# A change to a kernel

A Trainium2 kernel in raw Bass. Each change is traced through the code before it is run; then its result is given, and at the end why.

## The kernel

This version passes the check below. Parts that the changes do not touch are left out, as marked.

~~~python
from contextlib import ExitStack
import concourse.bass as bass
from concourse import mybir
ALU = mybir.AluOpType
ACT = mybir.ActivationFunctionType
AX_X = mybir.AxisListType.X
F32 = mybir.dt.float32
F32R = mybir.dt.float32r
U32 = mybir.dt.uint32
I32 = mybir.dt.int32
P = 128
BANK = 512
QUAD = 32
QUADS = P // QUAD
EPS = 1e-5
# ... lines 16 to 30 left out
    def cut(self, *shape):
        n = 1
        for d in shape:
            n *= d
        piece = self.tensor[:, self.at:self.at + n]
        self.at += n
        assert self.at <= self.width, (self.at, self.width)
        if len(shape) == 1:
            return piece
        names = "abcd"[:len(shape)]
        return piece.rearrange(f"p ({' '.join(names)}) -> p {' '.join(names)}",
                               **dict(zip(names, shape)))
def build(nc, x, attn_w, Wq, Wk, Wv, Wo, out_w, mlp_w, Wgate, Wup, Wdown, w_gate, w_up, w_down, out):
    batches, tokens, D = x.shape
    HD = Wq.shape[1]
    H = HD // P
    KD = D // P
# ... lines 48 to 54 left out
    CH = BANK // P
    TB = CH * P
    HALVES = tokens // TB
    BLOCKS = batches * HALVES
    STEPS = HALVES * H
# ... lines 60 to 66 left out
    x_blocks = x.rearrange("b (s c p) d -> (b s) p c d", p=P, c=CH)
# ... lines 68 to 70 left out
    kept_xq, kept_h2 = (nc.dram_tensor(name, (BLOCKS, QUADS, P, KD * CH * QUAD), F32).ap()
                        for name in ("kept_xq", "kept_h2"))
    kept_h4 = nc.dram_tensor("kept_h4", (2, QUADS, P, T4 * QUAD), F32).ap()
    PIECE_OF = ((1, 0), (1, 1), (0, 0), (0, 1), (2, 0), (2, 1))
    PIECE4 = (N4, N4, N4, N4, T4 // 2 * D, T4 // 2 * D)
    kept_w4 = [nc.dram_tensor(f"kept_w4_{m}", (P, PIECE4[m]), F32).ap() for m in range(len(PIECE_OF))]
    ctx = ExitStack()
    with ctx:
        def sb(name, shape, dt):
            return ctx.enter_context(nc.sbuf_tensor(name, shape, dt))
        def sem(name):
            return ctx.enter_context(nc.semaphore(name))
# ... lines 83 to 105 left out
        ident = sb("ident", [P, P], F32)
        causal = sb("causal", [P, 1, P], F32)
        nw_attn = sb("nw_attn", [P, KD], F32)
        nw_mlp = sb("nw_mlp", [P, KD], F32)
        nw_out = sb("nw_out", [P, 1], F32)
        eps = sb("eps", [P, 1], F32)
        warm = sb("warm", [P, 1], F32)
        WORK = 17500
        work = sb("work", [P, WORK], F32)
        one = Arena(work, WORK)
        x_in = one.cut(CH, D)
        v_sb = one.cut(2, CH, BANK)
        xn = one.cut(2, CH, D)
# ... lines 119 to 124 stand in the diff
        attn = one.cut(CH, P)
        oT = one.cut(CH, P)
        squares = one.cut(CH, P)
        squares16 = squares.rearrange("p c n -> p (c n)").bitcast(mybir.dt.bfloat16)\
            .rearrange("p (c d) -> p c d", c=CH)
        x2 = one.cut(CH, ROW)
        x2_end = one.at
        state = one.cut(CH - 1, P)
        carry = one.cut(H, P)
        assert one.at - not_yet >= 2 * WCOLS
        v_at = CH * D
        raw_w = [work[:, at:at + WCOLS].rearrange("p (k n) -> p k n", k=KD)
                 for at in (v_at, v_at + WCOLS, not_yet)]
# ... lines 138 to 144 stand in the diff
        down4_at = one.at
        w4_tile = one.cut(max(PIECE4))
        w4_scale = one.cut(3, max(PIECE4) // FP4_GROUP)
        grid_x = x_in.rearrange("p c d -> p (c d)")
        h_flat = h_sb.rearrange("p c d -> p (c d)")
        assert one.at - down4_at >= N4P and max(PIECE4) <= CH * D
        leaving = one.cut(QUADS, 2, CH * QUAD)
# ... lines 152 to 171 left out
        raw_gate4 = two.cut(KD, N4)
# ... lines 173 to 177 left out
        xq_in = two.cut(CH * D)
# ... lines 179 to 200 left out
        ps = ctx.enter_context(nc.psum_tensor("ps", [P, 8, BANK], F32))
        s_const = sem("s_const")
        def split_product(pe, out_ap, weight, activation, kinds, first, last, skip=False):
            for n, (wp, ap) in enumerate(PRODUCTS):
# ... lines 205 to 210 left out
        B_Q, B_K, B_V, B_SCORE, B_STATE, B_O, B_Y = 0, 1, 2, 3, 4, 5, 6
        B_TURN = B_V
# ... lines 213 to 219 stand in the diff
        w_parts = [(1, 0, FIRST), (0, 0, FIRST), (2, 0, BANK), (1, FIRST, HD), (0, FIRST, HD), (2, BANK, HD), (3, 0, D)]
        W_OUT = 6
        projections = ((Wq, wq), (Wk, wk), (Wv, wv), (Wo, wo))
        w_loaded = [sem(f"weight_part{i}_loaded") for i in range(len(w_parts))]
        w_hi, w_ready = sem("weight_hi_done"), sem("weight_ready")
        gu_loaded, gu_hi, gu_ready = sem("wgate_up_loaded"), sem("wgate_up_hi"), sem("wgate_up_ready")
# ... lines 226 to 234 stand in the diff
        k_done, k_ready = sem("k_done"), sem("k_ready")
        v_done, v_ready = sem("v_done"), sem("v_ready")
# ... lines 237 to 241 left out
        o_done, o_sq_ready, o_root_ready = sem("o_done"), sem("o_sq_ready"), sem("o_root_ready")
# ... lines 243 to 245 left out
        y_done, x2_summed, x2_sq_ready = sem("y_done"), sem("x2_summed"), sem("x2_sq_ready")
# ... lines 247 to 249 left out
        def updates(j):
            return CH if j < H else CH - 1
# ... lines 252 to 258 stand in the diff
        TMP, YY = 10, 11
        NEWTON = 4
        QUANTIZE = 9
        PIECES = len(PIECE_OF)
        B_GATE, B_UP, B_MLP, B_GATE4, B_UP4, B_TURN4, B_OUT4 = 0, 1, 2, 4, 5, 6, 7
        wdown_loaded, wdown_hi, wdown_ready = sem("wdown_loaded"), sem("wdown_hi"), sem("wdown_ready")
        w4_loaded, down4_loaded = sem("w_gate4_loaded"), sem("w_down4_loaded")
        w4_hi, w4_ready = sem("w4_hi"), sem("w4_ready")
        xq_loaded, h2_loaded, xb_loaded = sem("xq_loaded"), sem("h2_loaded"), sem("xb_loaded")
# ... lines 268 to 296 left out
                return ((B_GATE, B_SCORE), (B_GATE4, B_UP4))[e]
            return B_GATE4, UP4_BANKS[e]
# ... lines 299 to 313 stand in the diff
                    if not again:
                        sp.wait_ge(leaving_clear, 1)
# ... lines 316 to 319 left out
                    if o is not None:
                        sp.wait_ge(o_norm_ready, o)
                    sp.dma_start(moved.rearrange("b p x -> p b x"), leaving.rearrange("p b i x -> p b (i x)"))\
# ... lines 323 to 331 left out
                def attention_transfers(b, j, first, final):
                    t0, n0 = b * STEPS, b * HALVES
# ... lines 334 to 338 left out
                    if h == 0:
                        sp.wait_ge(gu_ready, n + 1)
                        if n:
                            sp.wait_ge(xq_stored, 16 * n)
                        else:
                            sp.wait_ge(h_turned, KD)
# ... lines 345 to 350 left out
                    if h == CH and 3 <= n <= PIECES:
                        sp.wait_ge(piece_ready, n)
                        sp.dma_start(kept_w4[n - 1], h_flat[:, 0:PIECE4[n - 1]]).then_inc(piece_stored, 16)
                    if h == (CH if n == BLOCKS - 1 else H - 1):
                        if n + 2 < BLOCKS:
                            sp.wait_ge(x_rounded, n + 1)
# ... lines 357 to 362 stand in the diff
                          .then_inc(h2_stored, 16)
                    if h in (CH + 1, CH + 2) and n < PIECES:
# ... lines 365 to 378 stand in the diff
                        sp.dma_start(raw_down4[0], kept_w4[4]).then_inc(down4_loaded, 16)
                        sp.wait_ge(h2_turned, BLOCKS)
                        sp.dma_start(raw_down4[1], kept_w4[5]).then_inc(down4_loaded, 16)
# ... lines 382 to 398 left out
                def load_turned(to, quads, done_sem):
                    for q in range(QUADS):
                        sp.dma_start(in_quads(to)[q * QUAD:(q + 1) * QUAD],
                                     quads[q].rearrange("(b p) x -> p b x", b=QUADS)).then_inc(done_sem, 16)
# ... lines 403 to 412 left out
                sp.wait_ge(o_done, batches * STEPS)
# ... lines 414 to 433 left out
                for n in range(BLOCKS):
                    exchange4(n * CH)
                    if n == 0:
                        sp.wait_ge(wdown_ready, 2)
                        sp.dma_start(xb, x_blocks[0]).then_inc(xb_loaded, 16)
                    if n == 2:
                        sp.wait_ge(h2_turned, BLOCKS + 1)
                        sp.dma_start(kept_h2[BLOCKS - 1].rearrange("a p x -> p a x"),
                                     leaving.rearrange("p a i x -> p a (i x)")).then_inc(h2_stored, 16)
# ... lines 443 to 445 left out
                    else:
                        sp.wait_ge(res_ready, n)
                        sp.dma_start(out_blocks[n - 1], res).then_inc(out_stored, 16)
                        sp.dma_start(xb, x_blocks[n]).then_inc(xb_loaded, 16)
# ... lines 450 to 472 left out
            def _(pool):
                pool.memset(ident[:, :], 0.0).then_inc(s_const, 1)
                pool.memset(causal[:, :, :], 1.0).then_inc(s_const, 1)
                pool.memset(eps[:, :], EPS).then_inc(s_const, 1)
                pool.memset(leaving[:, :, 1, :], 0.0).then_inc(leaving_clear, 1)
                pool.wait_ge(s_const, 3)
                pool.affine_select(out=ident[:, :], in_=ident[:, :], compare_op=ALU.not_equal, fill=1.0,
                                   base=0, pattern=[[-1, P]], channel_multiplier=1).then_inc(s_const, 1)
                pool.affine_select(out=causal[:, :, :], in_=causal[:, :, :], compare_op=ALU.is_ge, fill=0.0,
                                   base=0, pattern=[[0, 1], [1, P]], channel_multiplier=-1).then_inc(s_const, 1)
# ... lines 483 to 485 left out
                pool.memset(x2, 0.0).then_inc(x2_summed, 1)
                pool.sem_inc(product_ready, 1)
                for n in range(BLOCKS - 1):
                    pool.wait_ge(sum_read, n + 2)
                    for c in range(CH):
                        pool.wait_ge(g4_ready, n * CH + c + 2)
                        pool.tensor_tensor(res[:, c, :], res[:, c, :], g4[:, c, :], ALU.mult).then_inc(product_ready, 1)
# ... lines 493 to 498 left out
            def _(pe):
                def turn_h(k):
# ... lines 501 to 503 left out
                    done.then_inc(h_turned, 1)
                def project(w, bank, h, parity, done_sem):
# ... lines 506 to 528 left out
                    if h == H - 1:
                        done.then_inc(y_done, 1)
                pe.wait_ge(leaving_clear, 1)
# ... lines 532 to 548 stand in the diff
                    for wp in (HI, LO):
                        pe.matmul(ps[:, B_K, :], wk[:, wp, k, 0:P], hT[:, 0, HI, k, :], start=k == 0 and wp == HI,
                                  stop=False)
# ... lines 552 to 563 left out
                def gate_up4(n, c, halves=(0, 1), networks=(0, 1)):
                    for e in halves:
# ... lines 566 to 568 left out
                        for w, bank, done_sem in [both[i] for i in networks]:
# ... lines 570 to 574 left out
                            elif n == 0 and c == 0:
                                if e:
                                    pe.wait_ge(o_norm_ready, batches * STEPS)
                            elif n == 0 and c == 1:
                                pe.wait_ge(h4_ready, 2)
                                pe.wait_ge(x2_summed, BLOCKS + 1)
# ... lines 581 to 588 left out
                def score_and_project(b, j, final):
                    t0, n0 = b * STEPS, b * HALVES
# ... lines 591 to 593 left out
                    ahead = not (final and s == HALVES - 1)
# ... lines 595 to 600 left out
                    if h == CH and ahead:
                        pe.wait_ge(hT_ready, (n0 + s) * KD + 2 * KD)
# ... lines 603 to 613 left out
                    pe.wait_ge(v_ready, min(CH, STEPS - j) + t0 + j if final else t0 + j + CH)
                    if ahead or h < CH:
                        values(*((1, h, s) if h < CH else (0, h - CH, 1 - s)))
                def attend(b, j, first, final):
                    t0, n0 = b * STEPS, b * HALVES
                    h, s = j % H, j // H
                    ahead = not (final and s == HALVES - 1)
# ... lines 621 to 623 left out
                        pe.wait_ge(state_ready, b * UPDATES + updates_before(j))
                    for c in range(updates(j)):
                        done = pe.matmul(ps[:, B_STATE, c * P:(c + 1) * P], k_tok[:, c, :],
# ... lines 627 to 633 stand in the diff
                        turn_h(1)
                    pe.wait_ge(attn_ready, t0 + j + 1)
                    if not first or j:
                        pe.wait_ge(o_norm_ready, t0 + j)
                    for c in range(CH):
                        pe.matmul(ps[:, B_O, c * P:(c + 1) * P], attn[:, c, :], v_sb[:, half, c, hv:hv + P],
                                  start=c == 0, stop=s == 0 and c == 0, skip_group_check=True)
                    for c in range(0 if s else 1, CH):
                        before = carry[:, h, :] if c == 0 else state[:, c - 1, :]
# ... lines 643 to 646 left out
                    done.then_inc(o_done, 1)
                    if not first or j >= LAG:
                        if (j - LAG) % H == 0:
                            pe.wait_ge(w_ready, len(w_parts))
                            pe.wait_ge(x2_summed, n0 + s + 1)
# ... lines 652 to 737 left out
                pe.wait_ge(attn_ready, batches * STEPS)
# ... lines 739 to 770 left out
            @block.scalar
            def _(act):
# ... lines 773 to 779 stand in the diff
                    done.then_inc(h_ready, 1)
                def turned_hi(k, parity, value, banks=H_BANKS):
                    act.wait_ge(h_turned, value)
                    act.activation(hT[:, parity, HI, k, :], ps[:, banks[k], :], ACT.Copy,
# ... lines 784 to 790 stand in the diff
                def copy_k(value):
                    act.wait_ge(k_done, value)
                    act.activation(kT, ps[:, B_K, :], ACT.Copy).then_inc(k_ready, 1)
                def permute_k():
                    act.activation(k_perm,
                                   ps[:, B_K, :].rearrange("p (c b t) -> p c b t", b=QUADS, t=QUAD), ACT.Copy)\
                       .then_inc(k_perm_ready, 1)
                def copy_v(value, half, c, bank=B_V):
                    act.wait_ge(v_done, value)
                    act.activation(v_sb[:, half, c, :], ps[:, bank, :], ACT.Copy).then_inc(v_ready, 1)
                def o_hi(value):
                    act.wait_ge(oT_ready, value)
                    act.activation(onT[:, HI, :], oT.rearrange("p c n -> p (c n)"), ACT.Copy).then_inc(onT_hi, 1)
                def last_o_hi(value):
                    act.wait_ge(o_turned, value)
                    act.activation(onT[:, HI, :], ps[:, B_TURN, :], ACT.Copy).then_inc(onT_hi, 1)
                def o_root(value):
                    act.wait_ge(o_done, value)
# ... lines 809 to 817 left out
                def first_state(value, before):
# ... lines 819 to 821 left out
                    act.wait_ge(state_ready, before)
                    act.activation(state[:, 0, :], ps[:, B_STATE, 0:P], ACT.Copy).then_inc(state_ready, 1)
                def x2_squares(value):
                    act.wait_ge(x2_summed, value)
# ... lines 826 to 833 left out
                def normed_h2(value, to):
                    act.wait_ge(x2_ready, value)
                    if value <= BLOCKS:
                        act.wait_ge(xn_ready, min(value + 1, BLOCKS))
                        if value == BLOCKS:
                            act.wait_ge(x_rounded, BLOCKS)
                    else:
                        act.wait_ge(w4_ready, PIECES)
# ... lines 842 to 844 left out
                def xT_hi_of(n, turns):
                    for r in turns:
                        to, loaded, src, read = (xqT, xq_loaded, xq_in, (up4_done, n * 2 * CH)) if r < KD else \
                                                (h2T, h2_loaded, h2_in, (up_done, n * FT))
                        k = r % KD
                        if k == 0:
                            act.wait_ge(loaded, 16 * QUADS * (n + 1))
                            if n:
                                act.wait_ge(*read)
                            elif r == 0:
                                act.wait_ge(k_done, batches * STEPS)
                        act.activation(as_tokens(to[:, HI, k, :]), landed(src, k), ACT.Copy)\
                           .then_inc(xT_hi, 1)
                def weights4_hi(m, turned_piece):
# ... lines 859 to 862 left out
                    act.activation(to, turned_piece, ACT.Copy).then_inc(w4_hi, 1)
                def weight_hi(i):
                    n, c0, c1 = w_parts[i]
                    act.wait_ge(w_loaded[i], 16)
                    scale = nw_out[:, 0:1] if n == 3 else 1.0
                    act.activation(projections[n][1][:, HI, :, c0:c1], raw_w[n][:, :, c0:c1], ACT.Copy, scale=scale)\
                       .then_inc(w_hi, 1)
                def wgate_up_hi(b, s):
                    act.wait_ge(gu_loaded, 32 * (b * HALVES + s) + 32)
# ... lines 872 to 894 stand in the diff
                for i in range(4, len(w_parts)):
                    weight_hi(i)
# ... lines 897 to 900 left out
                def attention(b, j, first, final):
                    t0, n0 = b * STEPS, b * HALVES
                    h, s = j % H, j // H
                    last = j == STEPS - 1
                    ahead = not (final and s == HALVES - 1)
                    if final and last:
                        act.wait_ge(k_turned, 1)
                        act.wait_ge(ds_done, t0 + j)
                        act.activation(k_tok, chunks(ps[:, B_K, :]), ACT.Copy).then_inc(k_tok_ready, 1)
# ... lines 910 to 934 left out
                    if final and j == STEPS - LAG:
                        act.wait_ge(w4_loaded, 16 * KD)
                        act.wait_ge(k_tok_ready, t0 + j + 1)
                        act.wait_ge(oT_ready, t0 + j - 1)
                        for k in range(KD):
                            weights4_hi(2 + k, raw_gate4[:, k, :])
                        xT_hi_of(0, range(KD))
                    if final and last:
                        act.wait_ge(down4_loaded, 32)
                        act.wait_ge(q_done, batches * STEPS)
                        for k in range(2):
# ... lines 946 to 953 stand in the diff
                    attention(0, j, True, False)
                for b in range(batches - 1):
                    for j in range(ROLL, STEPS):
# ... lines 957 to 959 left out
                for j in range(ROLL, STEPS):
# ... lines 961 to 968 left out
                def hmT_hi(n, f):
                    act.wait_ge(hm_ready, n * FT + f + 1)
                    act.activation(hmT[:, f % 2, HI, :], hm, ACT.Copy).then_inc(hm_hi, 1)
# ... lines 972 to 992 left out
                act.sem_inc(g4_ready, 1)
# ... lines 994 to 997 left out
                def wdown_hi_of(i):
# ... lines 999 to 1001 left out
                    act.activation(wdown[:, HI, part, :], raw_wdown[:, part, :], ACT.Copy).then_inc(wdown_hi, 1)
# ... lines 1003 to 1042 left out
            def _(dve):
                def settled(ins, mine):
                    ins.then_inc(dve1, 1)
                    dve.wait_ge(dve1, mine.next())
                def inverse_root(arg, rt, to, mine, arg_ready=None):
                    y, u = small[:, YY, :], small[:, TMP, :]
                    settled(dve.reciprocal(y, small[:, rt, :]), mine)
                    settled(dve.tensor_tensor(u, y, y, ALU.mult), mine)
                    if arg_ready is not None:
# ... lines 1052 to 1087 stand in the diff
                                             hT[:, parity, HI, k, :].bitcast(F32), ALU.mult, ALU.subtract)\
                       .then_inc(hT_ready, 1)
                def o_lo(value):
                    dve.wait_ge(onT_hi, value)
                    dve.tensor_tensor(onT[:, LO, :], oT.rearrange("p c n -> p (c n)"), onT[:, HI, :].bitcast(F32),
                                      ALU.subtract).then_inc(onT_ready, 1)
                def last_o_lo(value):
                    dve.wait_ge(onT_hi, value)
                    dve.tensor_tensor(onT[:, LO, :], ps[:, B_TURN, :], onT[:, HI, :].bitcast(F32), ALU.subtract)\
                       .then_inc(onT_ready, 1)
                def residual(parity, value):
                    dve.wait_ge(y_done, value)
                    dve.wait_ge(x2_stored, value * 16)
                    dve.tensor_tensor(x2[:, :, 0:D], ps[:, B_Y:B_Y + 2, :].rearrange("p a (c d) -> p (a c) d", d=D),
                                      xn[:, parity, :, :], ALU.add).then_inc(x2_summed, 1)
                def x2_factor(value, mine):
# ... lines 1104 to 1106 left out
                    dve.sem_inc(x2_ready, 1)
# ... lines 1108 to 1117 left out
                def wgate_up_lo(b, s):
                    dve.wait_ge(gu_hi, b * HALVES + s + 1)
                    hi, lo = (r_gate_up[:, part, :, s, b * PIECE:(b + 1) * PIECE] for part in (HI, LO))
                    dve.scalar_tensor_tensor(lo, gu_piece, nw_mlp[:, s:s + 1], hi.bitcast(F32),
                                             ALU.mult, ALU.subtract).then_inc(gu_ready, 1)
# ... lines 1123 to 1135 left out
                def fp4_grid(data, g, mine):
                    settled(dve.tensor_scalar(g.bitcast(U32), data.bitcast(U32), EXPONENT, None, ALU.bitwise_and), mine)
                    settled(dve.tensor_scalar(g, g, 1.0, 1.5 * 2.0 ** 22, ALU.max, ALU.mult), mine)
                def fp4_add(data, g, mine, op=ALU.add):
                    settled(dve.tensor_tensor(data, data, g, op), mine)
                def fp4_scaled(data, scale):
                    return dve.tensor_tensor(groups_of(data), groups_of(data), wide(scale[:, 1, :]), ALU.mult)
                def turn_blocks(to, data, done_sem):
                    for k in range(KD):
# ... lines 1145 to 1162 stand in the diff
                def early_extras(b, j, mine):
                    h, s = j % H, j // H
                    n = b * HALVES + s
                    ahead, rounds_piece, final = n < BLOCKS - 1, 1 <= n <= PIECES, n == BLOCKS - 1
                    x_of_block = xn[:, s, :, :].rearrange("p c d -> p (c d)")
                    if rounds_piece:
                        piece, scale, grid_w = w4_of(n - 1)
                    if h == 0 and rounds_piece:
# ... lines 1171 to 1177 stand in the diff
                        x2_factor(n + 1, mine)
                    if h == 3 and rounds_piece:
                        fp4_add(piece, grid_w, mine, ALU.subtract)
# ... lines 1181 to 1185 left out
                    if h == CH + 1:
# ... lines 1187 to 1189 left out
                        elif rounds_piece:
                            dve.wait_ge(piece_stored, 16 * (n - KD))
# ... lines 1192 to 1206 left out
                def late_extras(b, j, mine):
                    h, s = j % H, j // H
                    n = b * HALVES + s
                    ahead, rounds_piece, final = n < BLOCKS - 1, 1 <= n <= PIECES, n == BLOCKS - 1
                    x_of_block = xn[:, s, :, :].rearrange("p c d -> p (c d)")
# ... lines 1212 to 1218 stand in the diff
                        fp4_scales(x_of_block, xq_new, x_scale, mine)
                    if h == 1:
                        wgate_up_lo(b, s)
                    if h == 1 and rounds_piece:
# ... lines 1223 to 1229 stand in the diff
                    if h == CH - 1 and rounds_piece:
                        settled(fp4_scaled(piece, scale), mine)
# ... lines 1232 to 1242 left out
                    if h == CH + 1 and final:
                        dve.wait_ge(xq_stored, 16 * n + 16)
# ... lines 1245 to 1249 left out
                    if h == CH + 3 and n < PIECES:
                        piece, scale, grid_w = w4_of(n)
# ... lines 1252 to 1254 left out
                def weights4_lo(m, turned_piece):
# ... lines 1256 to 1260 left out
                    if m < PIECES - 1:
                        dve.tensor_tensor(lo, turned_piece, hi.bitcast(F32), ALU.subtract).then_inc(w4_ready, 1)
# ... lines 1263 to 1267 left out
                    dve.tensor_scalar(lo[high, last, :].rearrange("p (o n) -> p o n", n=P),
                                      ident[high, :].rearrange("p (o n) -> p o n", o=1)
                                      .to_broadcast([P - REST4, D // P, P]), 0.0, None, ALU.mult)
                    dve.tensor_tensor(hi[high, last, :], turned_piece[high, last, :], hi[high, last, :].bitcast(F32),
                                      ALU.subtract).then_inc(w4_ready, 1)
                def turn_o():
                    dve.transpose(oT.rearrange("p c (a d) -> p c a d", a=QUADS), o_landed).then_inc(oT_ready, 1)
# ... lines 1275 to 1281 stand in the diff
                    n = n0 + s
                    ahead = not (final and s == HALVES - 1)
# ... lines 1284 to 1286 left out
                    if not (final and j == STEPS - 1):
# ... lines 1288 to 1300 left out
                    for c in range(updates(j)):
                        to = state[:, c, :] if c < CH - 1 else carry[:, h, :]
                        share = ps[:, B_STATE, c * P:(c + 1) * P]
                        if last is not None:
                            if c:
                                dve.wait_ge(state_ready, b * UPDATES + updates_before(j) + c)
                            dve.tensor_tensor(to, share, last, ALU.add).then_inc(state_ready, 1)
# ... lines 1308 to 1316 left out
                    if final and j >= PLAIN:
# ... lines 1318 to 1321 left out
                        dve.tensor_tensor(o_plain, ps[:, B_O, :].rearrange("p (c n) -> p c n", c=CH),
                                          factor.rearrange("p (c n) -> p c n", n=1).to_broadcast([P, CH, P]),
                                          ALU.mult).then_inc(o_norm_ready, 1)
                    else:
                        dve.wait_ge(moved_out, 16 * (t0 + j + 2))
                        dve.tensor_tensor(o_perm, ps[:, B_O, :].rearrange("p (c a d) -> p c a d", c=CH, a=QUADS),
                                          factor.rearrange("p (c a d) -> p c a d", a=1, d=1)
                                          .to_broadcast([P, CH, QUADS, QUAD]), ALU.mult).then_inc(o_norm_ready, 1)
# ... lines 1330 to 1361 left out
                def quantize_add(data):
                    dve.tensor_tensor(data, data, grid4, ALU.add).then_inc(dve2, 1)
# ... lines 1364 to 1381 left out
                def mlp_product(n, f):
                    dve.wait_ge(up_done, n * FT + f + 1)
                    dve.wait_ge(s_gate_ready, n * FT + f + 1)
                    dve.tensor_tensor(hm, ps[:, B_UP, :], s_gate, ALU.mult).then_inc(hm_ready, 1)
# ... lines 1386 to 1389 left out
                def product4(n, c, e):
# ... lines 1391 to 1393 left out
                    dve.tensor_tensor(h4[:, c % 2, e * HALF4:(e + 1) * HALF4], ps[:, banks4(n, c, e)[1], 0:HALF4],
                                      s_gate4[:, e, :], ALU.mult).then_inc(h4_ready, 1)
                def hq_lo(m):
                    dve.wait_ge(hq_hi, m + 1)
                    landing, to = hq_homes(m)
                    dve.tensor_tensor(to[:, LO, :, :].rearrange("p f (a t) -> p f a t", t=QUAD), turned4_sb(landing),
                                      to[:, HI, :, :].rearrange("p f (a t) -> p f a t", t=QUAD).bitcast(F32),
                                      ALU.subtract).then_inc(hqT_ready, 1)
                def last_hq_lo():
                    for i, (bank, f0, f1) in enumerate(((B_TURN4, 0, FIRST4), (B_OUT4, FIRST4, T4))):
                        dve.wait_ge(hq_hi, LAST4 + i + 1)
                        dve.tensor_tensor(hqT[:, LO, f0:f1, :],
                                          ps[:, bank, 0:(f1 - f0) * P].rearrange("p (f n) -> p f n", n=P),
                                          hqT[:, HI, f0:f1, :].bitcast(F32), ALU.subtract).then_inc(hqT_ready, 1)
                dve.sem_inc(sum_read, 1)
                dve.sem_inc(out_stored, 16)
# ... lines 1410 to 1414 left out
                def wdown_lo(i):
                    dve.wait_ge(wdown_hi, i + 1)
                    part = slice(i * FT // 2, (i + 1) * FT // 2)
                    dve.tensor_tensor(wdown[:, LO, part, :], raw_wdown[:, part, :], wdown[:, HI, part, :].bitcast(F32),
                                      ALU.subtract).then_inc(wdown_ready, 1)
                DVE_BLOCK = CH * (SCALE_STEPS + ROUND_STEPS)
                def networks(n, final):
                    mine = Tally(n * DVE_BLOCK)
                    for c in range(CH):
# ... lines 1424 to 1456 left out
                        if (n, c) == (2, 0):
                            dve.wait_ge(h2_ready, BLOCKS + 1)
                            dve.wait_ge(o_turned, STEPS - PLAIN - 1)
# ... lines 1460 to 1509 left out
~~~

## The check

Each version is built for the chip and then run in the instruction-level simulator with its race detector on. The run must end, and the outputs must be finite and agree with the reference within bounds. A version can fail by a data race, a semaphore race, a deadlock, NaN or inf, wrong values, a read of memory that it has not written, or a refusal by the build. The simulator fills memory that was never written with NaN and refuses most reads of bytes that still belong to an earlier tile.

## Change 1, to the kernel above

~~~diff
--- before.py
+++ after.py
@@ -119,6 +119,7 @@
         h_sb = one.cut(CH, D)
         qT_at = one.at
         qT = one.cut(2, TB)
+        factors = qT[:, 1, :].rearrange("p (c n) -> p c n", c=CH)
         kT = one.cut(TB)
         not_yet = one.at
         k_tok = one.cut(CH, P)
@@ -138,7 +139,8 @@
         raw_w.append(work[:, not_yet + WCOLS:not_yet + 2 * WCOLS].rearrange("p (h n) -> p h n", h=H))
         stats = one.cut(CH, 6)
         mv = one.cut(2, CH, 2)
-        rstd = one.cut(2, CH)
+        ln = one.cut(4, 2, CH)
+        ln_factor = one.cut(2, 2, CH)
         small = one.cut(12, CH)
         xq_new = one.cut(CH * D)
         x_scale = one.cut(3, CH * GX)
@@ -213,7 +215,8 @@
         H_BANKS, FIRST_H_BANKS = (B_K, B_SCORE), (B_STATE, B_SCORE)
         LAG, ROLL = 2, 3
         PLAIN = STEPS - LAG - 1
-        WARM = 9
+        WARM = 6
+        DVE_CENTRES = 1
         FIRST_V_BANKS = (B_O, B_STATE, B_TURN, B_Y)
         s_nw = sem("norm_weights_loaded")
         FIRST = 2 * P
@@ -226,9 +229,11 @@
         piece_loaded, piece_ready, piece_stored = sem("piece_loaded"), sem("piece_turned"), sem("piece_stored")
         x_rounded, xq_ready, xq_stored = sem("x_rounded"), sem("xq_turned"), sem("xq_stored")
         h2_ready, h2_turned, h2_stored = sem("h2_ready"), sem("h2_turned"), sem("h2_stored")
-        x_loaded, xn_ready, first_xn = sem("x_loaded"), sem("xn_ready"), sem("first_xn_chunks")
-        first_h = sem("first_h_chunks")
-        ln_arg_ready, ln_root_ready, rr_ready = sem("ln_arg_ready"), sem("ln_root_ready"), sem("rms_factor_ready")
+        x_loaded, xn_ready = sem("x_loaded"), sem("xn_ready")
+        first_x = [sem(f"first_x_chunk{c}_loaded") for c in range(CH)]
+        centred_by_dve, centred_by_act, diagonal = sem("first_x_centred_by_dve"), sem("first_x_centred_by_act"), sem("factor_diagonal")
+        minus_mean = sem("minus_mean_ready")
+        ln_arg_ready, ln_root_ready = sem("ln_arg_ready"), sem("ln_root_ready")
         h_ready, h_turned = sem("h_ready"), sem("h_turned")
         hT_hi, hT_ready = sem("hT_hi"), sem("hT_ready")
         q_done, q_ready = sem("q_done"), sem("q_ready")
@@ -252,7 +257,7 @@
         def updates_before(j):
             return sum(updates(i) for i in range(j))
         UPDATES = updates_before(STEPS)
-        LNA, LNR = 0, 1
+        LNA, LNR, LNY, LNU = 0, 1, 2, 3
         OA, OR, OS, RO = 2, 3, 4, 5
         XA, XR, XS = 6, 7, 8
         HR = 9
@@ -299,15 +304,11 @@
         with nc.Block() as block:
             @block.sync
             def _(sp):
-                sp.dma_start(x_in, x_blocks[0]).then_inc(x_loaded, 16)
+                for c in range(CH):
+                    sp.dma_start(x_in[:, c, :], x_blocks[0][:, c, :]).then_inc(first_x[c], 16)
                 for i, (n, c0, c1) in enumerate(w_parts):
                     w = projections[n][0].rearrange("(k p) n -> p k n", p=P)
                     sp.dma_start(raw_w[n][:, :, c0:c1], w[:, :, c0:c1]).then_inc(w_loaded[i], 16)
-                    if i == 1:
-                        for j, nw in enumerate((attn_w, mlp_w)):
-                            sp.dma_start((nw_attn, nw_mlp)[j][:, :], nw.rearrange("(k p) -> p k", p=P),
-                                         allow_slow_non_contiguous=True).then_inc(s_nw, 16)
-                        sp.dma_start(nw_out[:, :], out_w.rearrange("(p a) -> p a", a=1)).then_inc(s_nw, 16)
                 sp.wait_ge(xn_ready, 1)
                 sp.dma_start(x_in, x_blocks[1]).then_inc(x_loaded, 16)
                 def exchange(value, o=None, turned_o=None, again=True):
@@ -357,6 +358,14 @@
                             sp.dma_start(x_in, x_blocks[n + 2]).then_inc(x_loaded, 16)
                         sp.wait_ge(xq_ready, n + 1)
                         sp.dma_start(kept_xq[n].rearrange("a p x -> p a x"), in_quads(h_flat)).then_inc(xq_stored, 16)
+                    if final and j == STEPS - CH + 1:
+                        sp.wait_ge(piece_stored, 16 * (PIECES - 2))
+                        sp.wait_ge(o_done, b * STEPS + STEPS - CH)
+                        for k in range(KD):
+                            sp.dma_start(raw_gate4[:, k, :], kept_w4[2 + k]).then_inc(w4_loaded, 16)
+                        sp.wait_ge(xq_stored, 16)
+                        sp.wait_ge(x2_summed, BLOCKS)
+                        load_turned(xq_in, kept_xq[0], xq_loaded)
                     if h == CH + 1:
                         sp.wait_ge(h2_turned, n + 1)
                         sp.dma_start(kept_h2[(n + BLOCKS - 1) % BLOCKS].rearrange("a p x -> p a x"), in_quads(h_flat))\
@@ -365,14 +374,6 @@
                         if n:
                             sp.wait_ge(piece_ready, n)
                         load_piece(n, range(QUADS // 2) if h == CH + 1 else range(QUADS // 2, QUADS))
-                    if final and j == STEPS - CH + 1:
-                        sp.wait_ge(piece_stored, 16 * (PIECES - 2))
-                        sp.wait_ge(o_done, b * STEPS + STEPS - CH)
-                        for k in range(KD):
-                            sp.dma_start(raw_gate4[:, k, :], kept_w4[2 + k]).then_inc(w4_loaded, 16)
-                        sp.wait_ge(xq_stored, 16)
-                        sp.wait_ge(x2_summed, BLOCKS)
-                        load_turned(xq_in, kept_xq[0], xq_loaded)
                     if final and j == STEPS - LAG:
                         sp.wait_ge(piece_stored, 16 * (PIECES - 2))
                         sp.wait_ge(xq_ready, BLOCKS)
@@ -532,17 +533,15 @@
                 for i in range(WARM):
                     pe.matmul(ps[:, B_O, :], leaving[:, 0, 1, :], leaving[:, :, 1, :], start=True, stop=True)
                 pe.wait_ge(s_const, 5)
-                for c in range(CH):
-                    if c < CH - 1:
-                        pe.wait_ge(first_h, c + 1)
-                    else:
-                        pe.wait_ge(h_ready, 1)
-                    for k in range(KD):
-                        done = pe.transpose(ps[:, FIRST_H_BANKS[k], c * P:(c + 1) * P], h_sb[:, c, k * P:(k + 1) * P],
-                                            ident[:, :])
-                        if c == CH - 1:
-                            done.then_inc(h_turned, 1)
-                pe.matmul(ps[:, B_O, :], leaving[:, 0, 1, :], leaving[:, :, 1, :], start=True, stop=True)
+                pe.wait_ge(centred_by_dve, 1)
+                for k in range(KD):
+                    for c in range(CH):
+                        if c >= DVE_CENTRES:
+                            pe.wait_ge(centred_by_act, c - DVE_CENTRES + 1)
+                        pe.wait_ge(diagonal, c + 1)
+                        done = pe.matmul(ps[:, FIRST_H_BANKS[k], c * P:(c + 1) * P], h_sb[:, c, k * P:(k + 1) * P],
+                                         factors[:, c, :], start=True, stop=True)
+                    done.then_inc(h_turned, 1)
                 pe.wait_ge(w_ready, 1)
                 for k in range(KD):
                     pe.wait_ge(hT_hi, k + 1)
@@ -627,7 +626,7 @@
                                          v_sb[:, half, c, hv:hv + P], start=True, stop=True)
                     done.then_inc(ds_done, 1)
                     if h == CH - 1 and ahead:
-                        pe.wait_ge(h_ready, n0 + s + 2)
+                        pe.wait_ge(h_ready, n0 + s + 1)
                         pe.wait_ge(k_perm_ready, t0 + j + 2)
                         turn_h(0)
                         pe.wait_ge(attn_ready, t0 + j + 1)
@@ -773,7 +772,7 @@
                 def chunks(t):
                     return t.rearrange("p (c n) -> p c n", c=CH)
                 def normed_h(parity, value):
-                    act.wait_ge(rr_ready, value - 1)
+                    act.wait_ge(xn_ready, value)
                     act.wait_ge(gu_ready, value)
                     for c in range(CH):
                         done = act.activation(h_sb[:, c, :], xn[:, parity, c, :], ACT.Copy, scale=small[:, HR, c:c + 1])
@@ -784,7 +783,7 @@
                                    scale=nw_attn[:, k:k + 1]).then_inc(hT_hi, 1)
                 def ln_sqrt(value):
                     act.wait_ge(ln_arg_ready, value)
-                    act.activation(small[:, LNR, :], small[:, LNA, :], ACT.Sqrt).then_inc(ln_root_ready, 1)
+                    act.activation(ln[:, LNR, :, :], ln[:, LNA, :, :], ACT.Sqrt).then_inc(ln_root_ready, 1)
                 def copy_q(value, slot):
                     act.wait_ge(q_done, value)
                     act.activation(qT[:, slot, :], ps[:, B_Q, :], ACT.Copy).then_inc(q_ready, 1)
@@ -872,23 +871,23 @@
                     act.activation(r_gate_up[:, HI, :, s, b * PIECE:(b + 1) * PIECE], gu_piece, ACT.Copy,
                                    scale=nw_mlp[:, s:s + 1])\
                        .then_inc(gu_hi, 1)
+                for j, nw in enumerate((attn_w, mlp_w)):
+                    act.dma_start((nw_attn, nw_mlp)[j][:, :], nw.rearrange("(k p) -> p k", p=P),
+                                  allow_slow_non_contiguous=True).then_inc(s_nw, 16)
+                act.dma_start(nw_out[:, :], out_w.rearrange("(p a) -> p a", a=1)).then_inc(s_nw, 16)
                 act.wait_ge(s_const, 5)
                 act.activation(warm[:, :], eps[:, :], ACT.Sqrt)
                 ln_sqrt(1)
+                act.wait_ge(minus_mean, 1)
+                for c in range(DVE_CENTRES, CH):
+                    done = act.activation(h_sb[:, c, :], x_in[:, c, :], ACT.Identity, bias=small[:, XS, c:c + 1])
+                    done.then_inc(centred_by_act, 1)
                 weight_hi(0)
                 weight_hi(1)
-                ln_sqrt(2)
-                for c in range(CH):
-                    if c < CH - 1:
-                        act.wait_ge(first_xn, c + 1)
-                    else:
-                        act.wait_ge(xn_ready, 1)
-                    done = act.activation(h_sb[:, c, :], xn[:, 0, c, :], ACT.Copy, scale=small[:, HR, c:c + 1])
-                    done.then_inc(first_h if c < CH - 1 else h_ready, 1)
-                weight_hi(2)
                 act.wait_ge(s_nw, 48)
                 turned_hi(0, 0, 1, FIRST_H_BANKS)
                 turned_hi(1, 0, 2, FIRST_H_BANKS)
+                weight_hi(2)
                 weight_hi(3)
                 copy_k(1)
                 permute_k()
@@ -946,8 +945,8 @@
                             weights4_hi(4 + k, raw_down4[k])
                         last_o_hi(LAG)
                     o_root(t0 + j + 1)
-                    if h < 2 and ahead:
-                        ln_sqrt((n0 + s) * 2 + 2 + h + 1)
+                    if h == 0 and ahead:
+                        ln_sqrt(n0 + s + 2)
                     if h == 2 and ahead:
                         normed_h(1 - s, n0 + s + 2)
                 for j in range(ROLL):
@@ -1052,36 +1051,38 @@
                         dve.wait_ge(*arg_ready)
                     settled(dve.scalar_tensor_tensor(u, u, -0.5, small[:, arg, :], ALU.mult, ALU.mult), mine)
                     settled(dve.scalar_tensor_tensor(to, u, 1.5, y, ALU.add, ALU.mult), mine)
-                def ln_stats(parity, loaded, mine):
-                    dve.wait_ge(x_loaded, loaded)
-                    for c in range(CH):
+                def ln_stats(parity, n, mine):
+                    if n:
+                        dve.wait_ge(x_loaded, 16 * n)
+                    for c in range(CH):
+                        if n == 0:
+                            dve.wait_ge(first_x[c], 16)
                         done = dve.bn_stats(stats[:, c, :], x_in[:, c, :])
                     done.then_inc(dve1, 1)
                     dve.wait_ge(dve1, mine.next())
                     for c in range(CH):
                         done = dve.bn_aggr(mv[:, parity, c, :], stats[:, c, :])
                     settled(done, mine)
-                    dve.tensor_scalar(small[:, LNA, :], mv[:, parity, :, 1], EPS, None, ALU.add)\
+                    var = mv[:, parity, :, 1]
+                    dve.tensor_scalar(ln[:, LNA, 0, :], var, EPS, None, ALU.add)
+                    dve.tensor_scalar(ln[:, LNA, 1, :], var, 1.0 + EPS, EPS * EPS, ALU.mult, ALU.add)\
                        .then_inc(ln_arg_ready, 1)
-                def ln_second(parity, value, mine):
-                    dve.wait_ge(ln_root_ready, value)
-                    inverse_root(LNA, LNR, rstd[:, parity, :], mine)
-                    u = small[:, TMP, :]
-                    settled(dve.tensor_tensor(u, rstd[:, parity, :], rstd[:, parity, :], ALU.mult), mine)
-                    settled(dve.tensor_tensor(u, u, mv[:, parity, :, 1], ALU.mult), mine)
-                    dve.tensor_scalar(small[:, LNA, :], u, EPS, None, ALU.add).then_inc(ln_arg_ready, 1)
-                def normalize(parity, chunk_done=None):
+                def ln_roots(parity, n, mine):
+                    dve.wait_ge(ln_root_ready, n + 1)
+                    y, u = ln[:, LNY, :, :], ln[:, LNU, :, :]
+                    settled(dve.reciprocal(y, ln[:, LNR, :, :]), mine)
+                    settled(dve.tensor_tensor(u, y, y, ALU.mult), mine)
+                    settled(dve.scalar_tensor_tensor(u, u, -0.5, ln[:, LNA, :, :], ALU.mult, ALU.mult), mine)
+                    settled(dve.scalar_tensor_tensor(ln_factor[:, parity, :, :], u, 1.5, y, ALU.add, ALU.mult), mine)
+                def rms_factor(parity, mine):
+                    u = ln[:, LNU, 0, :]
+                    settled(dve.tensor_tensor(u, ln_factor[:, parity, 0, :], ln_factor[:, parity, 1, :], ALU.mult), mine)
+                    settled(dve.tensor_tensor(small[:, HR, :], u, ln[:, LNA, 0, :], ALU.mult), mine)
+                def normalize(parity):
                     for c in range(CH):
                         done = dve.tensor_scalar(xn[:, parity, c, :], x_in[:, c, :], mv[:, parity, c, 0:1],
-                                                 rstd[:, parity, c:c + 1], ALU.subtract, ALU.mult)
-                        if chunk_done is not None and c < CH - 1:
-                            done.then_inc(chunk_done, 1)
+                                                 ln_factor[:, parity, 0, c:c + 1], ALU.subtract, ALU.mult)
                     done.then_inc(xn_ready, 1)
-                def rms_factor(value, xn_value, mine):
-                    dve.wait_ge(ln_root_ready, value)
-                    inverse_root(LNA, LNR, small[:, HR, :], mine)
-                    dve.wait_ge(xn_ready, xn_value)
-                    dve.sem_inc(rr_ready, 1)
                 def turned_lo(k, parity, value, banks=H_BANKS):
                     dve.wait_ge(hT_hi, value)
                     dve.scalar_tensor_tensor(hT[:, parity, LO, k, :], ps[:, banks[k], :], nw_attn[:, k:k + 1],
@@ -1145,18 +1146,24 @@
                         done = dve.transpose(turned(to, k), by_quads(data, k))
                     done.then_inc(done_sem, 1)
                 before = Tally(0)
-                ln_stats(0, 16, before)
+                ln_stats(0, 0, before)
+                dve.tensor_scalar(small[:, XS, :], mv[:, 0, :, 0], -1.0, None, ALU.mult).then_inc(minus_mean, 1)
                 dve.sem_inc(gu_ready, 1)
-                ln_second(0, 1, before)
-                dve.wait_ge(ln_root_ready, 2)
-                inverse_root(LNA, LNR, small[:, HR, :], before)
-                normalize(0, first_xn)
+                for c in range(DVE_CENTRES):
+                    done = dve.tensor_scalar(h_sb[:, c, :], x_in[:, c, :], mv[:, 0, c, 0:1], None, ALU.subtract)
+                done.then_inc(centred_by_dve, 1)
+                ln_roots(0, 0, before)
+                dve.wait_ge(s_const, 5)
+                for c in range(CH):
+                    dve.tensor_scalar(factors[:, c, :], ident[:, :], ln_factor[:, 0, 1, c:c + 1], None, ALU.mult)\
+                       .then_inc(diagonal, 1)
                 weight_lo(0)
                 weight_lo(1)
                 dve.wait_ge(s_nw, 48)
                 turned_lo(0, 0, 1, FIRST_H_BANKS)
                 turned_lo(1, 0, 2, FIRST_H_BANKS)
                 weight_lo(2)
+                normalize(0)
                 def turn_k(value):
                     dve.wait_ge(moved_in, 16 * QUADS * value)
                     dve.transpose(k_tok.rearrange("p c (a d) -> p c a d", a=QUADS), k_landed).then_inc(k_tok_ready, 1)
@@ -1171,7 +1178,8 @@
                         dve.wait_ge(xq_ready, n)
                         fp4_grid(piece, grid_w, mine)
                     if h == 1 and ahead:
-                        ln_second(1 - s, 2 * n + 3, mine)
+                        ln_roots(1 - s, n + 1, mine)
+                        rms_factor(1 - s, mine)
                     if h == 2 and n:
                         residual(1 - s, n)
                     if h == 3:
@@ -1212,7 +1220,7 @@
                     if rounds_piece:
                         piece, scale, grid_w = w4_of(n - 1)
                     if h == 0 and ahead:
-                        ln_stats(1 - s, (n + 2) * 16, mine)
+                        ln_stats(1 - s, n + 1, mine)
                     if h == (0 if final else CH):
                         if n:
                             dve.wait_ge(xq_ready, n)
@@ -1223,7 +1231,6 @@
                         fp4_add(piece, grid_w, mine)
                     if h == 2 and ahead:
                         normalize(1 - s)
-                        rms_factor(2 * n + 4, n + 2, mine)
                     if h == CH - 1 and ahead:
                         turned_lo(0, 1 - s, n * KD + KD + 1)
                         turned_lo(1, 1 - s, n * KD + KD + 2)
@@ -1275,7 +1282,6 @@
                 for i in range(3, W_OUT):
                     weight_lo(i)
                 dve.wait_ge(attn_cleared, 1)
-                dve.wait_ge(s_const, 5)
                 def attention(b, j, first, final, mine):
                     t0, n0 = b * STEPS, b * HALVES
                     h, s = j % H, j // H
~~~

### Trace

1. Hunks in order.
 - `factors` is a view of qT slot 1.
 - `rstd` (8 words) becomes `ln` (32) and `ln_factor` (16).
 - WARM goes 9→6; `DVE_CENTRES = 1` is new.
 - Semaphores: `first_xn`, `first_h` and `rr_ready` go; `first_x[4]`, `centred_by_dve`, `centred_by_act`, `diagonal` and `minus_mean` come. LNY and LNU are new slots.
 - SP: x block 0 loads in four chunks, and the norm weights leave this queue. The raw_gate4/xq_in load moves ahead of the h2 store.
 - PE: transposes become matmuls against `factors`; the dummy B_O matmul goes; the h_ready target drops by one.
 - ACT: normed_h waits xn_ready, ln_sqrt handles two roots at once, the norm-weight DMAs arrive, Identity centring is new, weight_hi(2) moves, and there is one ln_sqrt per block.
 - DVE: ln_stats, ln_roots, rms_factor and normalize are rewritten; the prologue is reordered; extras change; the late s_const wait goes.

2. Algebra. Are two roots from the variance equal to the chained norms? With v the variance, r1 = (v+e)^-1/2. The mean square of xn is v/(v+e). Adding e gives (v(1+e)+e²)/(v+e). The code stores `1.0 + EPS, EPS * EPS` as the second argument, so r2 = (v(1+e)+e²)^-1/2 and the second factor is (v+e)·r1·r2. `rms_factor` multiplies factor 0, factor 1 and `ln[:, LNA, 0, :]`, which is that. For block 0, (x−mean)·r1·(v+e)·r1·r2 = (x−mean)·r2, and `factors` uses `ln_factor[:, 0, 1, c]`. Values agree. Each Newton step pairs LNR, LNA and LNY over the same [2, CH] shape.

3. The matmul. Out = stationary.T @ moving = h_sb chunk.T @ diag(r2), so column t is scaled by token t's factor, giving the turned, scaled h. Operands are fp32 in SBUF, output 128 columns in B_STATE (k=0) or B_SCORE (k=1). Each matmul has start and stop, and nothing accumulates afterwards, so clearing the bank's bits does no harm, as the Trainium skill's PSUM page describes.

4. First writes of the operands. h_sb chunk 0 comes from DVE, `centred_by_dve` 1; chunks 1..3 from ACT, `centred_by_act` 1..3. PE at c=1 waits 1, at c=3 waits 3. `diagonal` reaches c+1 before factors[c] is read. For k=1 the waits are already met. ACT's bias `small[:, XS, c]` is written before `minus_mean`. x_in chunks reach ACT through DVE's four `first_x` waits and then minus_mean. ident is complete: DVE waits s_const 5 before building the diagonals.

5. Do raw weights land on these bytes? H is 8 (h cases run to CH+3), D 256, WCOLS 2048. x_in is words 0..1024, v_sb 1024..5120, xn ..7168, h_sb ..8192, qT ..9216, kT ..9728. raw_w[0] and raw_w[1] fill v_sb exactly; raw_w[2] and the fourth start at not_yet = 9728. h_sb, factors and xn are untouched. The next writer of qT slot 1 is copy_q after a q_done, which PE raises after the factor matmuls.

6. PSUM banks. h_turned 1 follows all four k=0 matmuls, so B_STATE is finished when ACT reads it while PE writes B_SCORE. DVE's turned_lo(k) waits hT_hi k+1, after ACT's read of that bank. No pair meets.

7. Prologue deadlock? DVE: stats, minus_mean, centre, ln_roots(ln_root 1), diagonals, weight_lo(0) and (1), turned_lo, weight_lo(2), normalize(0). ACT: sqrt(1), centre, weight_hi(0) and (1), turned_hi, weight_hi(2). Every wait between the two, direct or through PE, points to an earlier entry of the other list. SP loads all weights before its xn_ready 1 wait, so DVE never needs SP beyond that point. xn_ready also frees x_in: ACT's centring is over by then through centred_by_act, h_turned, hT_hi and turned_lo.

8. Counts. x_loaded now first rises with block 1, and ln_stats(1−s, n+1) waits 16(n+1): 16 for n=0. ln_arg is n+1 per block; ACT at h=0 waits n+2, which late h=0 provides; DVE at h=1 waits ln_root n+2. h_ready for n=0 rises to 1 in normed_h, and PE waits n0+s+1 = 1; for n=6 it is 7. normed_h waits xn_ready n+2, given by normalize at h=2, which follows rms_factor at h=1, so HR is written. gu_ready is 1 plus one per block at h=1, enough for n+2.

9. Settled counts: ln work falls from 12 to 8 per block. `before` counts as it goes, and `mine` is passed along; the lines that make the attention tally are left out. Nothing printed fixes a constant for it.

10. Same-engine reads: LNA's first write has no increment, but its sibling that follows does, and ACT and ln_roots run after that sibling. DVE completes in order (its queue is strict FIFO, and the drain separates instructions), the same shape as bn_stats' last-only increment. ln_factor, LNU and HR writes are settled.

11. The moved SP load. j = STEPS−CH+1 has h = 5 = CH+1, the same step. Its waits need piece_stored 64, o_done of step 11 in the final batch, xq_stored 16 and x2_summed BLOCKS (residual at h=2 of the last block). None depends on the h2 store, so no cycle. h2_turned concerns h_flat, which the load does not write; raw_gate4 and xq_in are cut from `two`, and its own waits are kept. What overlays them is left out; x2_summed still follows wgate_up_lo on DVE.

12. Norm weights on the ACT queue: three DMAs, 48 in total, and both readers wait 48. A DMA may issue from ACT. XS is reused by later x2 work long after the centring. The removed late s_const wait is covered by the earlier one.

13. Space: growth is 40 words in a 17500-word arena. ROW, N4 and the group size are left out, so the total cannot be formed.

14. Weighing. No fault is found. The riskiest new access is PE's read of `factors` in qT slot 1 with mixed-engine h_sb chunks; `pe.wait_ge(diagonal, c + 1)` and the centred waits close it. Residual doubt lies in arena space and unseen overlays. The forecast is a pass.

Verdict before the run: it passes the check (chance of passing: 81 in 100).

### Result

The version passed the check.

## Why change 1 passed

A near version deadlocked:

~~~text
DeadlockException: Deadlock detected!
simulate(): machine quiescent with 21 timeline(s) still parked — deadlock:
  core 0 I-10850: parked on SemWait { wait: SyncWait { sync_type: semaphore, id: 137, ant_name: Some("hT_hi"), wait_mode: sem_ge_imm, wait_value: Some(3), wait_reg: None }, receive_overhead_ns: 7 }
  core 0 I-120: parked on SemWait { wait: SyncWait { sync_type: semaphore, id: 145, ant_name: Some("k_perm_ready"), wait_mode: sem_ge_imm, wait_value: Some(6), wait_reg: None }, receive_overhead_ns: 0 }
[cut]
~~~

From that version to this one:

~~~diff
--- before.py
+++ after.py
@@ -627,5 +627,5 @@
                     done.then_inc(ds_done, 1)
                     if h == CH - 1 and ahead:
-                        pe.wait_ge(h_ready, n0 + s + 2)
+                        pe.wait_ge(h_ready, n0 + s + 1)
                         pe.wait_ge(k_perm_ready, t0 + j + 2)
                         turn_h(0)
@@ -881,5 +881,5 @@
                 act.wait_ge(minus_mean, 1)
                 for c in range(DVE_CENTRES, CH):
-                    done = act.activation(h_sb[:, c, :], x_in[:, c, :], ACT.Identity, bias=ln[:, LNU, 1, c:c + 1])
+                    done = act.activation(h_sb[:, c, :], x_in[:, c, :], ACT.Identity, bias=small[:, XS, c:c + 1])
                     done.then_inc(centred_by_act, 1)
                 weight_hi(0)
@@ -1148,10 +1148,9 @@
                 before = Tally(0)
                 ln_stats(0, 0, before)
-                dve.tensor_scalar(ln[:, LNU, 1, :], mv[:, 0, :, 0], -1.0, None, ALU.mult).then_inc(minus_mean, 1)
+                dve.tensor_scalar(small[:, XS, :], mv[:, 0, :, 0], -1.0, None, ALU.mult).then_inc(minus_mean, 1)
                 dve.sem_inc(gu_ready, 1)
                 for c in range(DVE_CENTRES):
                     done = dve.tensor_scalar(h_sb[:, c, :], x_in[:, c, :], mv[:, 0, c, 0:1], None, ALU.subtract)
                 done.then_inc(centred_by_dve, 1)
-                dve.wait_ge(centred_by_act, CH - DVE_CENTRES)
                 ln_roots(0, 0, before)
                 dve.wait_ge(s_const, 5)
~~~

The easiest place to break was the count on `h_ready`. The old prologue raised it once, on its last chunk. Change 1 builds the first turned block from `factors` and no longer raises it, so the only printed increment left is `done.then_inc(h_ready, 1)` in `normed_h`.

During block 0 (n0 + s = 0), `normed_h(1 - s, n0 + s + 2)` at h = 2 brings the count to 1. At h = CH - 1 = 3 PE asks `pe.wait_ge(h_ready, n0 + s + 1)`, which is 1, then runs `turn_h(0)`. In block 6 both sides are 7.

The near version kept `n0 + s + 2`, which asks for 2. The second increment comes only in block 1, and ACT cannot get there without the turns that PE holds back. Its message fits: `hT_hi` parked at 3 is `turned_lo(0, 1 - s, n * KD + KD + 1)` with n = 0 and KD = 2, two of the increments being the prologue's. That PE itself was parked on `h_ready` is likely; the message is cut and does not show it, and the `k_perm_ready` 6 entry is not placed by the printed lines. The deciding rule comes from the code: a `wait_ge` target must not exceed the increments that can arrive while that wait is still parked.

The trace in hindsight. The forecast was right. Step 8 decided it, counting `h_ready` as 1 at n = 0 and 7 at n = 6.

Step 5 is false in "raw_w[2] and the fourth start at not_yet = 9728": the fourth starts at `not_yet + WCOLS` = 9728 + 2048 = 11776. h_sb, qT and xn still lie below both.

Step 10 is false in "the drain separates instructions", offered as completion order: the Trainium skill's VectorE page calls that drain a start-to-start gap, not a data-visibility fence. ACT's read of the first root argument has its increment only on the sibling instruction; the simulator's pass does not settle that on a chip.

Steps 9, 11 and 12 rested partly on left-out lines. The pass settles step 13's space doubt and, in the simulator, the overlays.

To carry over. When a change removes a prologue's increment of a semaphore that later loop trips share, recount every remaining increment against each wait target at the first and last trip.
